# A change to a kernel

A Trainium2 kernel in Tile for eight cores. Each change is traced through the code before it is run; then its result is given, and at the end why.

## The inputs

From the reference program:

~~~python
kernel_name = 'mk_conv_preact_d2_conv_nchw512_r2_324dd7'
~~~

The reference program's inputs, by name, type and shape, before any split over the cores:

~~~text
x: bfloat16 [4, 256, 32, 32]
L0_conv_h_qkv_w: bfloat16 [256, 384]
L0_conv_h_proj_w: bfloat16 [128, 128]
L0_conv_h_proj_b: bfloat16 [128]
L0_conv_l_q_w: bfloat16 [256, 128]
L0_conv_l_kv_w: bfloat16 [256, 256]
L0_conv_l_proj_w: bfloat16 [128, 128]
L0_conv_l_proj_b: bfloat16 [128]
L1_conv_weight: bfloat16 [256, 256, 3, 3]
L1_conv_bias: bfloat16 [256]
L1_conv_mask_weight: bfloat16 [256]
L1_conv_filter: bfloat16 [256, 1]
~~~

## The kernel

This version passes the check below.

~~~python
import numpy as np
import ml_dtypes
from concourse import mybir, bass
from concourse.libnrt import logical_to_physical_core_id, PhysicalAddress
from concourse.kernels.custom_comms.operand import get_peer_info
F32 = mybir.dt.float32
BF = mybir.dt.bfloat16
ALU = mybir.AluOpType
ACT = mybir.ActivationFunctionType
AX = mybir.AxisListType
SCALE = 32 ** (-0.5)
MAGIC = 12582912.0
PX, PY, IX, FL, WS, NT = 0, 32, 64, 80, 82, 84
def input_shard_spec():
    return {
        "x": (("core_a", "core_b"), None, None, None),
        "L1_conv_weight": (("core_a", "core_b", "hbm"), None, None, None),
    }
def _core_table():
    t = np.zeros((2, NT), np.float32)
    for h in range(2):
        t[h, PX:PX + 18] = h * 16 + np.arange(18)
        t[h, PY:PY + 32] = np.arange(32) + 1
        t[h, IX:IX + 16] = h * 16 + np.arange(16) + 1
        t[h, FL] = float(h == 1)
        t[h, FL + 1] = float(h == 0)
        t[h, WS] = 32 * t[h, IX:IX + 16].sum()
        t[h, WS + 1] = 16 * t[h, PY:PY + 32].sum()
    return t
def _core_weights():
    t = np.zeros((2, 128, 2, 4, 2), np.float32)
    p = np.arange(128)
    for h in range(2):
        for k in range(4):
            t[h, :, 0, k, 0] = h * 16 + 2 * (p // 16) + k // 2 + 1
            t[h, :, 0, k, 1] = 2 * (p % 16) + k % 2 + 1
            t[h, :, 1, k, 0] = h * 16 + 4 * k + p // 32 + 1
            t[h, :, 1, k, 1] = p % 32 + 1
    return t.reshape(2, 128, 16).astype(ml_dtypes.bfloat16)
def _const_bf():
    hsel = np.zeros((128, 4), np.float32)
    for p in range(128):
        hsel[p, p // 32] = 1.0
    return np.concatenate([np.eye(128, dtype=np.float32), hsel], 1).astype(ml_dtypes.bfloat16)
def _const_f32():
    g = np.zeros((128, 128), np.float32)
    for p in range(128):
        g[p, (p // 8) * 8:(p // 8) * 8 + 8] = 1.0 / 8192
    return g
def _peer(arm, r):
    base = int(arm.logical) - int(arm.logical) % 8
    return get_peer_info(arm.pa, PhysicalAddress.from_phys(logical_to_physical_core_id(base + r)))
def _to(p):
    return dict(pid=p.peer_pid, routing_id=p.peer_routing_id, dma_engine_mask=p.peer_dma_mask)
def kernel(tc, ins, outs):
    nc = tc.nc
    x, out = ins["x"], outs[0]
    POOL = [mybir.EngineType.Pool]
    ORDERED = {mybir.EngineType.Pool, mybir.EngineType.PE, mybir.EngineType.Activation, mybir.EngineType.DVE, mybir.EngineType.SP}
    bfc = nc.inline_tensor(_const_bf())
    f32c = nc.inline_tensor(_const_f32())
    ctab = nc.inline_tensor(_core_table())
    cwts = nc.inline_tensor(_core_weights())
    with tc.sbuf_pool(name="sb", bufs=1) as sb, \
            tc.psum_pool(name="pbig", bufs=2) as pbig, \
            tc.psum_pool(name="pmm", bufs=4) as pmm:
        def mm():
            return pmm.tile([128, 512], F32, name="mm")
        wt_mine = sb.tile([128, 576], BF, name="wt_mine")
        wt = sb.tile([128, 8, 576], BF, name="wt")
        msg = [sb.tile([128, 68], F32, name=f"msg{i}") for i in range(2)]
        xe = [sb.tile([128, 580], F32, name=f"xe{i}") for i in range(2)]
        recv = [sb.tile([128, 2, 8, 256], BF, name=f"recv{i}") for i in range(2)]
        with tc.collective(replica_groups=[list(range(8))],
                           shared_outs=[wt[:]] + [t[:, 0:68] for t in xe] + [t[:] for t in recv], sems=11) as cc, \
                tc.manual_schedule(engines=ORDERED):
            xf = [sb.tile([128, 1024], BF, name=f"xf{i}") for i in range(2)]
            for ct, q in ((0, nc.sync), (1, nc.scalar)):
                q.dma_start(out=xf[ct][:], in_=x[0, ct * 128:(ct + 1) * 128].rearrange("c h w -> c (h w)"))
            nc.scalar.preload_act_table_set("natural_log_exp_and_others")
            gmat = sb.tile([128, 128], F32, name="gmat")
            nc.sync.dma_start(out=gmat[:], in_=f32c[:])
            half = nc.sync.partition_id() % 2
            cbf = sb.tile([128, 132], BF, name="cbf")
            nc.gpsimd.dma_start(out=cbf[:], in_=bfc[:])
            ident, hsel = cbf[:, 0:128], cbf[:, 128:132]
            wkv = sb.tile([128, 2, 256], BF, name="wkv")
            nc.scalar.dma_start(out=wkv[:], in_=ins["L0_conv_l_kv_w"].rearrange("(t p) c -> p t c", p=128))
            xo = [sb.tile([128, 512], BF, name=f"xo{i}") for i in range(2)]
            for ct in range(2):
                nc.sync.dma_start(out=xo[ct][:].rearrange("p (r c) -> p r c", c=32),
                                  in_=x[0, ct * 128:(ct + 1) * 128, bass.ds(half * 16, 16), :])
            wlq = sb.tile([128, 2, 128], BF, name="wlq")
            nc.scalar.dma_start(out=wlq[:], in_=ins["L0_conv_l_q_w"].rearrange("(t p) c -> p t c", p=128))
            whq = sb.tile([128, 2, 384], BF, name="whq")
            nc.sync.dma_start(out=whq[:], in_=ins["L0_conv_h_qkv_w"].rearrange("(t p) c -> p t c", p=128))
            cw = sb.tile([32, 2304], BF, name="cw")
            nc.gpsimd.dma_start(out=cw[:], in_=ins["L1_conv_weight"].rearrange("o i a b -> o (i a b)"))
            tab = sb.tile([128, NT], F32, name="tab")
            nc.sync.dma_start(out=tab[:], in_=ctab[bass.ds(half, 1), :].to_broadcast([128, NT]))
            wts = sb.tile([128, 2, 4, 2], BF, name="wts")
            nc.sync.dma_start(out=wts[:].rearrange("p a k w -> p (a k w)"), in_=cwts[bass.ds(half, 1)].rearrange("o p f -> p (o f)"))
            wlp = sb.tile([128, 128], BF, name="wlp")
            nc.sync.dma_start(out=wlp[:], in_=ins["L0_conv_l_proj_w"][:, :])
            whp = sb.tile([128, 128], BF, name="whp")
            nc.sync.dma_start(out=whp[:], in_=ins["L0_conv_h_proj_w"].rearrange("(h d) c -> d h c", h=4))
            small = sb.tile([128, 8], BF, name="small")
            for k, nm in ((6, "L0_conv_h_proj_b"), (7, "L0_conv_l_proj_b")):
                nc.sync.dma_start(out=small[:, k:k + 1], in_=ins[nm].rearrange("(p o) -> p o", o=1))
            for k, nm in ((2, "L1_conv_mask_weight"), (0, "L1_conv_bias")):
                nc.gpsimd.dma_start(out=small[:, k:k + 2], in_=ins[nm].rearrange("(t p) -> p t", p=128))
            nc.gpsimd.dma_start(out=small[:, 4:6], in_=ins["L1_conv_filter"].rearrange("(t p) o -> p (t o)", p=128))
            warm = sb.tile([128, 512], BF, name="warm")
            nc.vector.memset(warm[:], 0.0)
            kz = sb.tile([128, 4, 256], BF, name="kz")
            nc.vector.memset(kz[:], 0.0)
            for h in range(4):
                p = (h * 32 + 64) % 128
                nc.vector.memset(kz[p:p + 1, h, :], 1.0)
            xr = [sb.tile([128, 18, 34], BF, name=f"xr{i}") for i in range(2)]
            for ct in range(2):
                nc.vector.memset(xr[ct][:, :, 0:34:33], 0.0)
            eps = sb.tile([128, 1], F32, name="eps")
            nc.vector.memset(eps[:], 1e-5)
            def heat(bank, n):
                for k in range(n):
                    nc.tensor.matmul(bank, lhsT=warm[:, 0:128], rhs=warm[:], start=True, stop=True)
            gps = mm()
            heat(gps[:], 10)
            def rstd(dst, nv):
                nc.scalar.activation(out=dst, in_=nv, func=ACT.Ln, bias=eps[:], scale=-1.0)
                nc.scalar.activation(out=dst, in_=dst, func=ACT.Exp, scale=-0.5)
            me = sb.tile([128, 2, 2], F32, name="me")
            p2 = [sb.tile([128, 16, 16], F32, name=f"p2_{ct}") for ct in range(2)]
            for ct in range(2):
                p1 = sb.tile([128, 16, 32], F32, name=f"p1_{ct}")
                v = xf[ct][:].rearrange("p (a t c) -> p a t c", t=2, c=32)
                nc.vector.tensor_tensor(out=p1[:], in0=v[:, :, 0], in1=v[:, :, 1], op=ALU.add)
                w = p1[:].rearrange("p a (b t) -> p a b t", t=2)
                nc.vector.scalar_tensor_tensor(out=p2[ct][:], in0=w[:, :, :, 0], scalar=1.0, in1=w[:, :, :, 1],
                                               op0=ALU.mult, op1=ALU.add, accum_out=me[:, ct, 0:1])
                sq = sb.tile([128, 1024], BF, name="sq")
                nc.scalar.activation(out=sq[:], in_=xf[ct][:], func=ACT.Square, accum_out=me[:, ct, 1:2])
            nmxw = sb.tile([128, 4, 128], BF, name="nmxw")
            nc.vector.memset(nmxw[:], 0.0)
            onesw = sb.tile([128, 512], BF, name="onesw")
            nc.vector.memset(onesw[:], 1.0)
            nc.tensor.matmul(gps[:, 0:4], lhsT=gmat[:], rhs=me[:].rearrange("p a b -> p (a b)"), start=True, stop=True)
            gm = sb.tile([128, 2, 2], F32, name="gm")
            nc.vector.tensor_copy(out=gm[:], in_=gps[:, 0:4].rearrange("p (a b) -> p a b", b=2))
            rs = sb.tile([128, 2], F32, name="rs")
            nb = sb.tile([128, 2], F32, name="nb")
            nc.vector.tensor_tensor(out=rs[:], in0=gm[:, :, 0], in1=gm[:, :, 0], op=ALU.mult)
            nc.vector.tensor_tensor(out=rs[:], in0=rs[:], in1=gm[:, :, 1], op=ALU.subtract)
            xtp = mm()
            xtb = xtp[:].bitcast(BF)
            for k in range(4):
                nc.tensor.transpose(xtb[:, k * 128:(k + 1) * 128], xo[0][:, k * 128:(k + 1) * 128], ident)
            xt = sb.tile([128, 512], BF, name="xt")
            nc.vector.tensor_copy(out=xt[:], in_=xtb[:, 0:512])
            rstd(rs[:], rs[:])
            rs4 = sb.tile([128, 2], F32, name="rs4")
            nc.vector.scalar_tensor_tensor(out=nb[:], in0=gm[:, :, 0], scalar=-1.0, in1=rs[:], op0=ALU.mult, op1=ALU.mult)
            nc.vector.tensor_scalar(out=rs4[:], in0=rs[:], scalar1=0.25, scalar2=None, op0=ALU.mult)
            wps = pbig.tile([128, 1024], F32, name="big")
            wpb = wps[:].bitcast(BF)
            cwv = cw[:].rearrange("o (i t) -> o i t", t=9)
            for ct in range(2):
                for t in range(9):
                    nc.tensor.transpose(wpb[:, (ct * 9 + t) * 32:(ct * 9 + t + 1) * 32],
                                        cwv[:, ct * 128:(ct + 1) * 128, t], cbf[0:32, 0:32])
            pn = [sb.tile([128, 256], BF, name=f"pn{i}") for i in range(2)]
            xn = [sb.tile([128, 512], BF, name=f"xn{i}") for i in range(2)]
            def par(ap):
                return ap.rearrange("p (a r c) -> p r a c", r=2, c=32)
            for ct in range(2):
                nc.vector.tensor_scalar(out=pn[ct][:], in0=p2[ct][:].rearrange("p a b -> p (a b)"), scalar1=rs4[:, ct:ct + 1],
                                        scalar2=nb[:, ct:ct + 1], op0=ALU.mult, op1=ALU.add)
            nc.scalar.activation(out=xn[1][:].rearrange("p (r a c) -> p r a c", r=2, c=32), in_=par(xo[1][:]),
                                 func=ACT.Identity, scale=rs[:, 1:2], bias=nb[:, 1:2])
            nc.vector.tensor_scalar(out=xn[0][:].rearrange("p (r a c) -> p r a c", r=2, c=32), in0=par(xo[0][:]),
                                    scalar1=rs[:, 0:1], scalar2=nb[:, 0:1], op0=ALU.mult, op1=ALU.add)
            xnv = [xn[ct][:].rearrange("p (r w c) -> p r c w", r=2, c=2) for ct in range(2)]
            kps = [mm(), mm()]
            qps = [mm(), mm()]
            qa = [sb.tile([128, 512], BF, name=f"qa{i}") for i in range(2)]
            heat(kps[0][:], 4)
            for pr in range(2):
                c = slice(pr * 64, pr * 64 + 64)
                for ct in range(2):
                    nc.tensor.matmul(kps[pr][c, 0:256], lhsT=wkv[:, ct, c], rhs=pn[ct][:], start=ct == 0, stop=ct == 1)
            for pr in range(2):
                c = slice(pr * 64, pr * 64 + 64)
                for ct in (1, 0):
                    nc.tensor.matmul(qps[pr][c], lhsT=wlq[:, ct, c], rhs=xn[ct][:], start=ct == 1, stop=ct == 0)
            nc.scalar.copy(out=wt_mine[:], in_=wpb[:, 0:576])
            for h in range(4):
                e_ = nc.scalar.copy if h < 2 else nc.vector.tensor_copy
                e_(out=kz[h * 32:(h + 1) * 32, h, :], in_=kps[h // 2][h * 32:(h + 1) * 32, 0:256])
            nc.scalar.copy(out=qa[0][0:64], in_=qps[0][0:64])
            nc.vector.tensor_copy(out=qa[1][64:128], in_=qps[1][64:128])
            qs = sb.tile([128, 512], BF, name="qs")
            ks = sb.tile([128, 512], BF, name="ks")
            def hproj(j, dst):
                ps = mm()
                for ct in range(2):
                    nc.tensor.matmul(ps[:], lhsT=whq[:, ct, j * 128:(j + 1) * 128], rhs=xnv[ct], start=ct == 0, stop=ct == 1)
                nc.scalar.copy(out=dst[:], in_=ps[:])
            def scores(pr, b2):
                sps = pbig.tile([128, 1024], F32, name="big")
                for b in range(2):
                    for i in range(2):
                        h, blk = pr * 2 + i, b2 * 2 + b
                        nc.tensor.matmul(sps[:, i * 512 + b * 256:i * 512 + (b + 1) * 256],
                                         lhsT=qa[pr][h * 32:(h + 1) * 32, blk * 128:(blk + 1) * 128],
                                         rhs=kz[h * 32:(h + 1) * 32, h, :], start=True, stop=True)
                return sps
            def maxima(pr, b2, sps):
                c = (pr * 64 + 64) % 128
                nc.vector.tensor_reduce(out=nmxw[:, b2 * 2:b2 * 2 + 2, c:c + 64:32].rearrange("p b i -> p i b"),
                                        in_=sps[:].rearrange("p (i b k) -> p i b k", i=2, b=2), axis=AX.X, op=ALU.max, negate=True)
            def maxima_t(pr):
                c = (pr * 64 + 64) % 128
                nt = mm()
                for blk in range(4):
                    nc.tensor.matmul(nt[c:c + 64, blk * 128:(blk + 1) * 128], lhsT=nmxw[:, blk, c:c + 64], rhs=ident,
                                     start=True, stop=True)
                nc.scalar.copy(out=qa[pr][c:c + 64], in_=nt[c:c + 64])
            pt = sb.tile([128, 2, 4, 512], BF, name="pt")
            def probs(h, kb):
                tps = mm()
                nc.tensor.matmul(tps[:], lhsT=kz[:, h, kb * 128:(kb + 1) * 128], rhs=qa[h // 2][:], start=True, stop=True)
                nc.scalar.activation(out=pt[:, kb, h, :], in_=tps[:], func=ACT.Exp, scale=SCALE)
            hproj(0, qs)
            s0 = scores(0, 0)
            s1 = scores(0, 1)
            hproj(1, ks)
            maxima(0, 0, s0)
            maxima(0, 1, s1)
            winc = cc.remote_dma_broadcast_einops(wt[:], wt_mine[:], remote_sem=cc.sems[0], repeat="R p f -> S p R f")
            cc.wait_inc(cc.sems[0], winc, acquire=[wt[:]])
            smf = sb.tile([128, 8], F32, name="smf")
            nc.gpsimd.tensor_copy(out=smf[:], in_=small[:])
            tabm = sb.tile([128, 64], F32, name="tabm")
            nc.gpsimd.tensor_scalar(out=tabm[:], in0=tab[:, 0:64], scalar1=MAGIC, scalar2=None, op0=ALU.add)
            nmw = sb.tile([128, 2], F32, name="nmw")
            nc.gpsimd.tensor_scalar(out=nmw[:], in0=smf[:, 4:6], scalar1=1.0, scalar2=-2.0 / 31, op0=ALU.is_equal, op1=ALU.mult)
            nc.gpsimd.tensor_tensor(out=nmw[:], in0=nmw[:], in1=smf[:, 2:4], op=ALU.mult)
            wc = sb.tile([128, 2, 2, 9, 128], BF, name="wc")
            wr = wt[:].rearrange("p (h r) (c t o) -> p c h t r o", h=2, c=2, t=9)
            for ct in range(2):
                for o in range(2):
                    for r in range(4):
                        nc.gpsimd.tensor_copy(out=wc[:, ct, o, :, r * 32:(r + 1) * 32], in_=wr[:, ct, o, :, r, :])
            prod = sb.tile([128, 4, 4, 128], BF, name="prod")
            nc.vector.tensor_tensor(out=prod[:], in0=qs[:].rearrange("p (n w) -> p n w", n=4).unsqueeze(2).to_broadcast([128, 4, 4, 128]),
                                    in1=ks[:].rearrange("p (m w) -> p m w", m=4).unsqueeze(1).to_broadcast([128, 4, 4, 128]), op=ALU.mult)
            ps = mm()
            for n in range(4):
                for ct in range(2):
                    nc.tensor.matmul(ps[:, n * 128:(n + 1) * 128], lhsT=xnv[ct][:, n // 2, n % 2],
                                     rhs=whq[:, ct, 256:384], start=ct == 0, stop=ct == 1)
            vs = sb.tile([128, 4, 128], BF, name="vs")
            nc.scalar.copy(out=vs[:].rearrange("p m (d h) -> p m d h", h=4),
                           in_=ps[:].rearrange("p (m h d) -> p m d h", m=4, h=4))
            vps = mm()
            for kb in range(2):
                for ct in range(2):
                    nc.tensor.matmul(vps[:, kb * 128:(kb + 1) * 128], lhsT=pn[ct][:, kb * 128:(kb + 1) * 128],
                                     rhs=wkv[:, ct, 128:256], start=ct == 0, stop=ct == 1)
            vl = sb.tile([128, 2, 128], BF, name="vl")
            nc.scalar.copy(out=vl[:].rearrange("p k c -> p (k c)"), in_=vps[:, 0:256])
            s0 = scores(1, 0)
            maxima_t(0)
            scp = mm()
            heat(scp[:], 3)
            probs(0, 0)
            probs(0, 1)
            for n in range(4):
                for m in range(4):
                    nc.tensor.matmul(scp[:, (n * 4 + m) * 4:(n * 4 + m) * 4 + 4], lhsT=prod[:, n, m], rhs=hsel, start=True, stop=True)
            s1 = scores(1, 1)
            maxima(1, 0, s0)
            hm = sb.tile([128, 4, 4], F32, name="hm")
            e = sb.tile([128, 4, 4, 4], F32, name="e")
            a = sb.tile([128, 4, 4, 4], BF, name="a")
            hs = sb.tile([128, 4, 4], F32, name="hs")
            scv = scp[:, 0:64].rearrange("p (n m h) -> p n m h", n=4, m=4)
            nc.vector.tensor_reduce(out=hm[:], in_=scv.rearrange("p n m h -> p n h m"), axis=AX.X, op=ALU.max)
            nc.vector.tensor_tensor(out=e[:], in0=scv, in1=hm[:].unsqueeze(2).to_broadcast([128, 4, 4, 4]), op=ALU.subtract)
            nc.scalar.activation(out=e[:], in_=e[:], func=ACT.Exp, scale=SCALE)
            maxima(1, 1, s1)
            nc.vector.tensor_reduce(out=hs[:], in_=e[:].rearrange("p n m h -> p n h m"), axis=AX.X, op=ALU.add)
            nc.vector.reciprocal(out=hs[:], in_=hs[:])
            nc.vector.tensor_tensor(out=a[:], in0=e[:], in1=hs[:].unsqueeze(2).to_broadcast([128, 4, 4, 4]), op=ALU.mult)
            probs(1, 0)
            probs(1, 1)
            ld = pbig.tile([128, 1024], F32, name="big")
            lo, dn = ld[:, 0:512], ld[:, 512:1024]
            def mix(pr):
                for acc, w in ((dn, lambda h, kb: onesw[:, 0:32]), (lo, lambda h, kb: vl[:, kb, h * 32:(h + 1) * 32])):
                    for kb in range(2):
                        for h in (pr * 2, pr * 2 + 1):
                            nc.tensor.matmul(acc[h * 32:(h + 1) * 32], lhsT=w(h, kb), rhs=pt[:, kb, h], start=kb == 0, stop=kb == 1)
            hpp = mm()
            nc.tensor.matmul(hpp[:], lhsT=ident, rhs=par(xo[0][:]), start=True, stop=False)
            mix(0)
            maxima_t(1)
            cvp = [None, pbig.tile([128, 1024], F32, name="big")]
            idle = cvp[1][:, 512:1024]
            hmp = cvp[1]
            pv = [sb.tile([128, 4, 128], BF, name=f"pv{n}") for n in range(4)]
            htp = mm()
            htv = htp[:].rearrange("p (r w c) -> p r c w", r=2, c=2)
            def hmix(n):
                nc.vector.tensor_tensor(out=pv[n][:].rearrange("p m (d h) -> p m d h", h=4),
                                        in0=vs[:].rearrange("p m (d h) -> p m d h", h=4),
                                        in1=a[:, n].unsqueeze(2).to_broadcast([128, 4, 32, 4]), op=ALU.mult)
                for m in range(4):
                    nc.tensor.matmul(htv[:, n // 2, n % 2], lhsT=pv[n][:, m], rhs=ident, start=m == 0, stop=m == 3)
            hmix(0)
            hmix(1)
            probs(2, 0)
            hmix(2)
            hmix(3)
            hts = sb.tile([128, 512], BF, name="hts")
            nc.scalar.copy(out=hts[:], in_=htp[:])
            probs(2, 1)
            for n in range(4):
                for m in range(4):
                    nc.tensor.matmul(hmp[:, 0:2], lhsT=pv[n][:, m], rhs=wts[:, 0, n], start=n + m == 0, stop=n + m == 6)
            hmo = sb.tile([128, 2], F32, name="hmo")
            nc.tensor.matmul(hpp[:], lhsT=whp[:], rhs=hts[:], start=False, stop=True)
            whpf = sb.tile([128, 128], F32, name="whpf")
            nc.gpsimd.tensor_copy(out=whpf[:], in_=whp[:])
            scr = [sb.tile([128, 3, 512], BF, name=f"scr{ct}") for ct in range(2)]
            xm = sb.tile([128, 2], F32, name="xm")
            tabp = sb.tile([128, 16], F32, name="tabp")
            nc.gpsimd.tensor_copy(out=tabp[:].rearrange("p (r a) -> p r a", r=2), in_=tab[:, IX:IX + 16].rearrange("p (a r) -> p r a", r=2))
            wlpf = sb.tile([128, 128], F32, name="wlpf")
            nc.gpsimd.tensor_copy(out=wlpf[:], in_=wlp[:])
            for k, w in ((0, tab[:, IX:IX + 16].unsqueeze(2)), (1, tab[:, PY:PY + 32].unsqueeze(1))):
                nc.vector.scalar_tensor_tensor(out=scr[1][:, 1 + k].rearrange("p (q c) -> p q c", c=32),
                                               in0=xo[1][:].rearrange("p (q c) -> p q c", c=32), scalar=smf[:, 7:8],
                                               in1=w.to_broadcast([128, 16, 32]), op0=ALU.add, op1=ALU.mult, accum_out=xm[:, k:k + 1])
                if k == 0:
                    nc.vector.tensor_copy(out=hmo[:], in_=hmp[:, 0:2])
            own = [xe[ct][:, 68:580].rearrange("p (q c) -> p q c", c=32) for ct in range(2)]
            def residual(ct, ps):
                nc.scalar.activation(out=own[ct].rearrange("p (a r) c -> p r a c", r=2),
                                     in_=ps[:].rearrange("p (r a c) -> p r a c", r=2, c=32),
                                     func=ACT.Identity, bias=smf[:, 6 + ct:7 + ct], accum_out=msg[ct][:, 0:1])
                nc.gpsimd.tensor_copy(out=msg[ct][:, 4:36], in_=own[ct][:, 15, :])
                nc.gpsimd.tensor_copy(out=msg[ct][:, 36:68], in_=own[ct][:, 0, :])
            def square(ct):
                if ct:
                    nc.scalar.activation(out=scr[ct][:, 0], in_=xe[ct][:, 68:580], func=ACT.Square, accum_out=msg[ct][:, 1:2])
                else:
                    nc.vector.scalar_tensor_tensor(out=scr[ct][:, 0], in0=xe[ct][:, 68:580], scalar=1.0, in1=xe[ct][:, 68:580],
                                                   op0=ALU.mult, op1=ALU.mult, accum_out=msg[ct][:, 1:2])
            def exchange(ct):
                for arm in tc.SwitchCoreId(POOL, n=128):
                    p = _peer(arm, (int(arm.logical) % 8) ^ 1)
                    cc.remote_dma(xe[ct][:, 0:68], msg[ct][:], remote_sem=cc.sems[1 + ct], **_to(p))
                    cc.wait_inc(cc.sems[1 + ct], bin(p.peer_dma_mask).count("1"), acquire=[xe[ct][:, 0:68]])
            residual(0, hpp)
            probs(3, 0)
            for k in range(4):
                nc.tensor.matmul(hmp[:, 4:6], lhsT=xt[:, k * 128:(k + 1) * 128], rhs=wts[:, 1, k], start=k == 0, stop=False)
            nc.tensor.matmul(hmp[:, 4:6], lhsT=whpf[:], rhs=hmo[:], start=False, stop=True)
            nc.vector.scalar_tensor_tensor(out=msg[0][:, 2:4], in0=tab[:, WS:WS + 2], scalar=smf[:, 6:7], in1=hmp[:, 4:6],
                                           op0=ALU.mult, op1=ALU.add)
            square(0)
            exchange(0)
            probs(3, 1)
            lpp = mm()
            nc.tensor.matmul(lpp[:], lhsT=ident, rhs=par(xo[1][:]), start=True, stop=False)
            heat(idle, 2)
            mix(1)
            rl = sb.tile([128, 512], F32, name="rl")
            los = sb.tile([128, 512], BF, name="los")
            gx = [sb.tile([128, 576], F32, name=f"gx{ct}") for ct in range(2)]
            ab = [sb.tile([128, 64], F32, name=f"ab{ct}") for ct in range(2)]
            def mask(ct):
                gp = mm()
                for k, src in enumerate((msg[ct], xe[ct])):
                    nc.tensor.matmul(gp[:, 0:2], lhsT=gmat[:], rhs=src[:, 0:2], start=k == 0, stop=k == 1)
                s = sb.tile([128, 4], F32, name=f"s{ct}")
                nc.vector.tensor_tensor(out=s[:], in0=msg[ct][:, 0:4], in1=xe[ct][:, 0:4], op=ALU.add)
                g = sb.tile([128, 2], F32, name=f"g{ct}")
                nc.vector.tensor_scalar(out=g[:], in0=gp[:, 0:2], scalar1=1.0, scalar2=None, op0=ALU.mult)
                nv = sb.tile([128, 1], F32, name=f"nv{ct}")
                nc.vector.scalar_tensor_tensor(out=nv[:], in0=g[:, 0:1], scalar=g[:, 0:1], in1=g[:, 1:2], op0=ALU.mult, op1=ALU.subtract)
                r = sb.tile([128, 1], F32, name=f"r{ct}")
                n_ = sb.tile([128, 1], F32, name=f"n{ct}")
                rstd(r[:], nv[:])
                z = sb.tile([128, 4], F32, name=f"z{ct}")
                nc.vector.scalar_tensor_tensor(out=z[:, 0:1], in0=g[:, 0:1], scalar=-1024.0, in1=s[:, 0:1], op0=ALU.mult, op1=ALU.add)
                nc.vector.scalar_tensor_tensor(out=z[:, 2:4], in0=g[:, 0:1].to_broadcast([128, 2]), scalar=-16896.0, in1=s[:, 2:4],
                                               op0=ALU.mult, op1=ALU.add)
                yield
                nc.vector.tensor_scalar(out=z[:, 0:1], in0=z[:, 0:1], scalar1=r[:], scalar2=1e-9, op0=ALU.mult, op1=ALU.max)
                nc.vector.scalar_tensor_tensor(out=n_[:], in0=g[:, 0:1], scalar=-1.0, in1=r[:], op0=ALU.mult, op1=ALU.mult)
                nc.vector.tensor_scalar(out=z[:, 2:4], in0=z[:, 2:4], scalar1=r[:], scalar2=None, op0=ALU.mult)
                nc.scalar.activation(out=gx[ct][:, 32:544], in_=xe[ct][:, 68:580], func=ACT.Identity, scale=r[:], bias=n_[:])
                halo = gx[ct][:].rearrange("p (q c) -> p q c", c=32)[:, 0:18:17]
                nc.gpsimd.tensor_scalar(out=halo, in0=xe[ct][:, 4:68].rearrange("p (q c) -> p q c", c=32), scalar1=r[:], scalar2=n_[:],
                                        op0=ALU.mult, op1=ALU.add)
                nc.gpsimd.tensor_tensor(out=halo, in0=halo, in1=tab[:, FL:FL + 2].unsqueeze(2).to_broadcast([128, 2, 32]), op=ALU.mult)
                nc.vector.reciprocal(out=z[:, 0:1], in_=z[:, 0:1])
                yield
                mu = sb.tile([128, 2], F32, name=f"mu{ct}")
                nc.vector.tensor_scalar(out=mu[:], in0=z[:, 2:4], scalar1=z[:, 0:1], scalar2=MAGIC, op0=ALU.mult, op1=ALU.add)
                nc.vector.tensor_scalar(out=mu[:], in0=mu[:], scalar1=MAGIC + 1.0, scalar2=MAGIC + 32.0, op0=ALU.max, op1=ALU.min)
                yield
                nc.vector.tensor_tensor(out=ab[ct][:].rearrange("p (a c) -> p a c", a=2), in0=tabm[:].rearrange("p (a c) -> p a c", a=2),
                                        in1=mu[:].unsqueeze(2).to_broadcast([128, 2, 32]), op=ALU.subtract)
                nc.vector.scalar_tensor_tensor(out=ab[ct][:], in0=ab[ct][:], scalar=-1.0, in1=ab[ct][:], op0=ALU.mult, op1=ALU.max)
                nc.vector.tensor_scalar(out=ab[ct][:], in0=ab[ct][:], scalar1=nmw[:, ct:ct + 1], scalar2=0.5, op0=ALU.mult, op1=ALU.add)
                yield
            mk = [sb.tile([128, 18, 32], F32, name=f"mk{ct}") for ct in range(2)]
            pm = [sb.tile([128, 18, 32], BF, name=f"pm{ct}") for ct in range(2)]
            def outer(ct, lo_, hi, eng):
                n = hi - lo_
                eng.tensor_tensor(out=mk[ct][:, lo_:hi], in0=ab[ct][:, lo_:hi].unsqueeze(2).to_broadcast([128, n, 32]),
                                  in1=ab[ct][:, PY:PY + 32].unsqueeze(1).to_broadcast([128, n, 32]), op=ALU.add)
            def apply(ct, lo_, hi, relu):
                nc.vector.scalar_tensor_tensor(out=pm[ct][:, lo_:hi].rearrange("p q c -> p (q c)"),
                                               in0=mk[ct][:, lo_:hi].rearrange("p q c -> p (q c)"), scalar=-1.0,
                                               in1=gx[ct][:, lo_ * 32:hi * 32], op0=ALU.max, op1=ALU.mult)
                if relu:
                    nc.scalar.activation(out=xr[ct][:, lo_:hi, 1:33], in_=pm[ct][:, lo_:hi], func=ACT.Relu)
                else:
                    nc.vector.tensor_scalar(out=xr[ct][:, lo_:hi, 1:33], in0=pm[ct][:, lo_:hi], scalar1=0.0, scalar2=None, op0=ALU.max)
            def conv(ct, o, ph, taps=range(9)):
                r0, n = ph * 8, 8
                for t in taps:
                    nc.tensor.matmul(cvp[o][:, ph * 512:ph * 512 + 256].rearrange("p (r c) -> p r c", c=32),
                                     lhsT=wc[:, ct, o, t],
                                     rhs=xr[ct][:, r0 + t // 3:r0 + t // 3 + n, t % 3:t % 3 + 32],
                                     start=ct == 0 and t == 0, stop=ct == 1 and t == 8)
            m0, m1 = mask(0), mask(1)
            next(m0)
            nc.scalar.activation(out=rl[:], in_=dn, func=ACT.Ln)
            nc.scalar.activation(out=rl[:], in_=rl[:], func=ACT.Exp, scale=-1.0)
            next(m0)
            nc.vector.tensor_tensor(out=los[:], in0=lo, in1=rl[:], op=ALU.mult)
            cvp[0] = pbig.tile([128, 1024], F32, name="big")
            next(m0)
            lm = sb.tile([128, 2], F32, name="lm")
            heat(idle, 5)
            nc.tensor.matmul(lpp[:], lhsT=wlp[:], rhs=los[:], start=False, stop=True)
            residual(1, lpp)
            next(m0)
            outer(0, 0, 10, nc.gpsimd)
            outer(0, 10, 18, nc.gpsimd)
            for k, w in ((0, tabp[:, 0:16].unsqueeze(2)), (1, tab[:, PY:PY + 32].unsqueeze(1))):
                nc.vector.scalar_tensor_tensor(out=scr[1][:, 1 + k].rearrange("p (q c) -> p q c", c=32),
                                               in0=los[:].rearrange("p (q c) -> p q c", c=32), scalar=1.0,
                                               in1=w.to_broadcast([128, 16, 32]), op0=ALU.mult, op1=ALU.mult, accum_out=lm[:, k:k + 1])
            apply(0, 0, 10, False)
            heat(idle, 4)
            mp = mm()
            nc.tensor.matmul(mp[:, 0:2], lhsT=wlpf[:], rhs=lm[:], start=True, stop=True)
            nc.vector.tensor_tensor(out=msg[1][:, 2:4], in0=mp[:, 0:2], in1=xm[:], op=ALU.add)
            square(1)
            exchange(1)
            heat(idle, 2)
            conv(0, 0, 0)
            apply(0, 10, 18, False)
            next(m1)
            next(m1)
            conv(0, 1, 0)
            conv(0, 0, 1)
            conv(0, 1, 1)
            next(m1)
            next(m1)
            outer(1, 0, 10, nc.vector)
            outer(1, 10, 18, nc.gpsimd)
            apply(1, 0, 10, False)
            apply(1, 10, 18, True)
            fin = sb.tile([128, 2, 2, 256], BF, name="fin")
            pieces = [(ph, o) for ph in range(2) for o in range(2)]
            def store(k, g, eng, kind):
                ph, o = pieces[k]
                for arm in tc.SwitchCoreId(kind, n=128):
                    if int(arm.logical) % 8 == 0:
                        n = 0
                        for s_ in range(4 * g, 4 * g + 4):
                            if s_:
                                src = PhysicalAddress.from_phys(logical_to_physical_core_id(int(arm.logical) + s_))
                                n += bin(get_peer_info(src, arm.pa).peer_dma_mask).count("1")
                        cc.wait_inc(cc.sems[3 + 2 * k + g], n, acquire=[recv[o][:, ph, max(4 * g, 1):4 * g + 4]])
                        for b in range(2 * g, 2 * g + 2):
                            eng.dma_start(out=out[b, o * 128:(o + 1) * 128].rearrange("c (h r) w -> c h (r w)", h=2)[:, :, ph * 256:(ph + 1) * 256],
                                          in_=recv[o][:, ph, 2 * b:2 * b + 2])
            for k, (ph, o) in enumerate(pieces):
                conv(1, o, ph)
                nc.vector.scalar_tensor_tensor(out=fin[:, o, ph], in0=cvp[o][:, ph * 512:ph * 512 + 256], scalar=smf[:, o:o + 1],
                                               in1=xe[o][:, 68 + ph * 256:68 + (ph + 1) * 256], op0=ALU.add, op1=ALU.add)
                nc.scalar.copy(out=recv[o][:, ph, 0], in_=fin[:, o, ph])
                for arm in tc.SwitchCoreId(POOL, n=128):
                    r = int(arm.logical) % 8
                    if r:
                        cc.remote_dma(recv[o][:, ph, r], fin[:, o, ph], remote_sem=cc.sems[3 + 2 * k + r // 4], **_to(_peer(arm, 0)))
                if k > 0:
                    store(k - 1, 1, nc.gpsimd, POOL)
            store(3, 1, nc.gpsimd, POOL)
            for k in range(4):
                store(k, 0, nc.sync, POOL + [mybir.EngineType.SP])
~~~

## The check

Each version is built for the chip and then run in the instruction-level simulator with its race detector on. The run must end, and the outputs must be finite and agree with the reference within bounds. A version can fail by a data race, a semaphore race, a deadlock, NaN or inf, wrong values, a read of memory that it has not written, or a refusal by the build. The simulator fills memory that was never written with NaN and refuses most reads of bytes that still belong to an earlier tile. Tile gives a tile its slot at its first write; tiles of one tag take their slots in the order in which the code first writes them, while other ready work may be reordered; a deadlock over slots is found when the kernel is built.

## Change 1, to the kernel above

~~~diff
--- before.py
+++ after.py
@@ -28,7 +28,7 @@
         t[h, WS + 1] = 16 * t[h, PY:PY + 32].sum()
     return t
 def _core_weights():
-    t = np.zeros((2, 128, 2, 4, 2), np.float32)
+    t = np.zeros((2, 128, 3, 4, 2), np.float32)
     p = np.arange(128)
     for h in range(2):
         for k in range(4):
@@ -36,7 +36,9 @@
             t[h, :, 0, k, 1] = 2 * (p % 16) + k % 2 + 1
             t[h, :, 1, k, 0] = h * 16 + 4 * k + p // 32 + 1
             t[h, :, 1, k, 1] = p % 32 + 1
-    return t.reshape(2, 128, 16).astype(ml_dtypes.bfloat16)
+            t[h, :, 2, k, 0] = h * 16 + 2 * ((k % 2) * 4 + p // 32) + k // 2 + 1
+            t[h, :, 2, k, 1] = p % 32 + 1
+    return t.reshape(2, 128, 24).astype(ml_dtypes.bfloat16)
 def _const_bf():
     hsel = np.zeros((128, 4), np.float32)
     for p in range(128):
@@ -98,7 +100,7 @@
             nc.gpsimd.dma_start(out=cw[:], in_=ins["L1_conv_weight"].rearrange("o i a b -> o (i a b)"))
             tab = sb.tile([128, NT], F32, name="tab")
             nc.sync.dma_start(out=tab[:], in_=ctab[bass.ds(half, 1), :].to_broadcast([128, NT]))
-            wts = sb.tile([128, 2, 4, 2], BF, name="wts")
+            wts = sb.tile([128, 3, 4, 2], BF, name="wts")
             nc.sync.dma_start(out=wts[:].rearrange("p a k w -> p (a k w)"), in_=cwts[bass.ds(half, 1)].rearrange("o p f -> p (o f)"))
             wlp = sb.tile([128, 128], BF, name="wlp")
             nc.sync.dma_start(out=wlp[:], in_=ins["L0_conv_l_proj_w"][:, :])
@@ -120,6 +122,9 @@
             xr = [sb.tile([128, 18, 34], BF, name=f"xr{i}") for i in range(2)]
             for ct in range(2):
                 nc.vector.memset(xr[ct][:, :, 0:34:33], 0.0)
+            eps2 = sb.tile([128, 2], F32, name="eps2")
+            nc.vector.memset(eps2[:], 0.0)
+            nc.vector.memset(eps2[:, 1:2], 1e-5)
             eps = sb.tile([128, 1], F32, name="eps")
             nc.vector.memset(eps[:], 1e-5)
             def heat(bank, n):
@@ -154,10 +159,10 @@
             nc.vector.tensor_tensor(out=rs[:], in0=rs[:], in1=gm[:, :, 1], op=ALU.subtract)
             xtp = mm()
             xtb = xtp[:].bitcast(BF)
-            for k in range(4):
-                nc.tensor.transpose(xtb[:, k * 128:(k + 1) * 128], xo[0][:, k * 128:(k + 1) * 128], ident)
-            xt = sb.tile([128, 512], BF, name="xt")
-            nc.vector.tensor_copy(out=xt[:], in_=xtb[:, 0:512])
+            for k in range(8):
+                nc.tensor.transpose(xtb[:, k * 128:(k + 1) * 128], xo[k // 4][:, k % 4 * 128:(k % 4 + 1) * 128], ident)
+            xt = sb.tile([128, 2, 4, 128], BF, name="xt")
+            nc.vector.tensor_copy(out=xt[:].rearrange("p t k c -> p (t k c)"), in_=xtb[:])
             rstd(rs[:], rs[:])
             rs4 = sb.tile([128, 2], F32, name="rs4")
             nc.vector.scalar_tensor_tensor(out=nb[:], in0=gm[:, :, 0], scalar=-1.0, in1=rs[:], op0=ALU.mult, op1=ALU.mult)
@@ -225,7 +230,7 @@
                 for blk in range(4):
                     nc.tensor.matmul(nt[c:c + 64, blk * 128:(blk + 1) * 128], lhsT=nmxw[:, blk, c:c + 64], rhs=ident,
                                      start=True, stop=True)
-                nc.scalar.copy(out=qa[pr][c:c + 64], in_=nt[c:c + 64])
+                (nc.vector.tensor_copy if pr else nc.scalar.copy)(out=qa[pr][c:c + 64], in_=nt[c:c + 64])
             pt = sb.tile([128, 2, 4, 512], BF, name="pt")
             def probs(h, kb):
                 tps = mm()
@@ -233,10 +238,9 @@
                 nc.scalar.activation(out=pt[:, kb, h, :], in_=tps[:], func=ACT.Exp, scale=SCALE)
             hproj(0, qs)
             s0 = scores(0, 0)
+            hproj(1, ks)
             s1 = scores(0, 1)
-            hproj(1, ks)
             maxima(0, 0, s0)
-            maxima(0, 1, s1)
             winc = cc.remote_dma_broadcast_einops(wt[:], wt_mine[:], remote_sem=cc.sems[0], repeat="R p f -> S p R f")
             cc.wait_inc(cc.sems[0], winc, acquire=[wt[:]])
             smf = sb.tile([128, 8], F32, name="smf")
@@ -246,6 +250,10 @@
             nmw = sb.tile([128, 2], F32, name="nmw")
             nc.gpsimd.tensor_scalar(out=nmw[:], in0=smf[:, 4:6], scalar1=1.0, scalar2=-2.0 / 31, op0=ALU.is_equal, op1=ALU.mult)
             nc.gpsimd.tensor_tensor(out=nmw[:], in0=nmw[:], in1=smf[:, 2:4], op=ALU.mult)
+            whpf = sb.tile([128, 128], F32, name="whpf")
+            nc.gpsimd.tensor_copy(out=whpf[:], in_=whp[:])
+            wlpf = sb.tile([128, 128], F32, name="wlpf")
+            nc.gpsimd.tensor_copy(out=wlpf[:], in_=wlp[:])
             wc = sb.tile([128, 2, 2, 9, 128], BF, name="wc")
             wr = wt[:].rearrange("p (h r) (c t o) -> p c h t r o", h=2, c=2, t=9)
             for ct in range(2):
@@ -255,6 +263,7 @@
             prod = sb.tile([128, 4, 4, 128], BF, name="prod")
             nc.vector.tensor_tensor(out=prod[:], in0=qs[:].rearrange("p (n w) -> p n w", n=4).unsqueeze(2).to_broadcast([128, 4, 4, 128]),
                                     in1=ks[:].rearrange("p (m w) -> p m w", m=4).unsqueeze(1).to_broadcast([128, 4, 4, 128]), op=ALU.mult)
+            maxima(0, 1, s1)
             ps = mm()
             for n in range(4):
                 for ct in range(2):
@@ -271,16 +280,13 @@
             vl = sb.tile([128, 2, 128], BF, name="vl")
             nc.scalar.copy(out=vl[:].rearrange("p k c -> p (k c)"), in_=vps[:, 0:256])
             s0 = scores(1, 0)
-            maxima_t(0)
             scp = mm()
-            heat(scp[:], 3)
-            probs(0, 0)
-            probs(0, 1)
+            heat(scp[:], 4)
             for n in range(4):
                 for m in range(4):
                     nc.tensor.matmul(scp[:, (n * 4 + m) * 4:(n * 4 + m) * 4 + 4], lhsT=prod[:, n, m], rhs=hsel, start=True, stop=True)
+            maxima_t(0)
             s1 = scores(1, 1)
-            maxima(1, 0, s0)
             hm = sb.tile([128, 4, 4], F32, name="hm")
             e = sb.tile([128, 4, 4, 4], F32, name="e")
             a = sb.tile([128, 4, 4, 4], BF, name="a")
@@ -289,7 +295,9 @@
             nc.vector.tensor_reduce(out=hm[:], in_=scv.rearrange("p n m h -> p n h m"), axis=AX.X, op=ALU.max)
             nc.vector.tensor_tensor(out=e[:], in0=scv, in1=hm[:].unsqueeze(2).to_broadcast([128, 4, 4, 4]), op=ALU.subtract)
             nc.scalar.activation(out=e[:], in_=e[:], func=ACT.Exp, scale=SCALE)
-            maxima(1, 1, s1)
+            maxima(1, 0, s0)
+            probs(0, 0)
+            probs(0, 1)
             nc.vector.tensor_reduce(out=hs[:], in_=e[:].rearrange("p n m h -> p n h m"), axis=AX.X, op=ALU.add)
             nc.vector.reciprocal(out=hs[:], in_=hs[:])
             nc.vector.tensor_tensor(out=a[:], in0=e[:], in1=hs[:].unsqueeze(2).to_broadcast([128, 4, 4, 4]), op=ALU.mult)
@@ -302,13 +310,9 @@
                     for kb in range(2):
                         for h in (pr * 2, pr * 2 + 1):
                             nc.tensor.matmul(acc[h * 32:(h + 1) * 32], lhsT=w(h, kb), rhs=pt[:, kb, h], start=kb == 0, stop=kb == 1)
-            hpp = mm()
-            nc.tensor.matmul(hpp[:], lhsT=ident, rhs=par(xo[0][:]), start=True, stop=False)
             mix(0)
-            maxima_t(1)
             cvp = [None, pbig.tile([128, 1024], F32, name="big")]
             idle = cvp[1][:, 512:1024]
-            hmp = cvp[1]
             pv = [sb.tile([128, 4, 128], BF, name=f"pv{n}") for n in range(4)]
             htp = mm()
             htv = htp[:].rearrange("p (r w c) -> p r c w", r=2, c=2)
@@ -318,33 +322,21 @@
                                         in1=a[:, n].unsqueeze(2).to_broadcast([128, 4, 32, 4]), op=ALU.mult)
                 for m in range(4):
                     nc.tensor.matmul(htv[:, n // 2, n % 2], lhsT=pv[n][:, m], rhs=ident, start=m == 0, stop=m == 3)
-            hmix(0)
-            hmix(1)
-            probs(2, 0)
-            hmix(2)
-            hmix(3)
+            for n in range(4):
+                hmix(n)
             hts = sb.tile([128, 512], BF, name="hts")
             nc.scalar.copy(out=hts[:], in_=htp[:])
-            probs(2, 1)
+            maxima(1, 1, s1)
+            hmp = mm()
             for n in range(4):
                 for m in range(4):
                     nc.tensor.matmul(hmp[:, 0:2], lhsT=pv[n][:, m], rhs=wts[:, 0, n], start=n + m == 0, stop=n + m == 6)
             hmo = sb.tile([128, 2], F32, name="hmo")
+            nc.vector.tensor_copy(out=hmo[:], in_=hmp[:, 0:2])
+            hpp = mm()
+            nc.tensor.matmul(hpp[:], lhsT=ident, rhs=par(xo[0][:]), start=True, stop=False)
             nc.tensor.matmul(hpp[:], lhsT=whp[:], rhs=hts[:], start=False, stop=True)
-            whpf = sb.tile([128, 128], F32, name="whpf")
-            nc.gpsimd.tensor_copy(out=whpf[:], in_=whp[:])
-            scr = [sb.tile([128, 3, 512], BF, name=f"scr{ct}") for ct in range(2)]
-            xm = sb.tile([128, 2], F32, name="xm")
-            tabp = sb.tile([128, 16], F32, name="tabp")
-            nc.gpsimd.tensor_copy(out=tabp[:].rearrange("p (r a) -> p r a", r=2), in_=tab[:, IX:IX + 16].rearrange("p (a r) -> p r a", r=2))
-            wlpf = sb.tile([128, 128], F32, name="wlpf")
-            nc.gpsimd.tensor_copy(out=wlpf[:], in_=wlp[:])
-            for k, w in ((0, tab[:, IX:IX + 16].unsqueeze(2)), (1, tab[:, PY:PY + 32].unsqueeze(1))):
-                nc.vector.scalar_tensor_tensor(out=scr[1][:, 1 + k].rearrange("p (q c) -> p q c", c=32),
-                                               in0=xo[1][:].rearrange("p (q c) -> p q c", c=32), scalar=smf[:, 7:8],
-                                               in1=w.to_broadcast([128, 16, 32]), op0=ALU.add, op1=ALU.mult, accum_out=xm[:, k:k + 1])
-                if k == 0:
-                    nc.vector.tensor_copy(out=hmo[:], in_=hmp[:, 0:2])
+            scr = sb.tile([128, 512], BF, name="scr")
             own = [xe[ct][:, 68:580].rearrange("p (q c) -> p q c", c=32) for ct in range(2)]
             def residual(ct, ps):
                 nc.scalar.activation(out=own[ct].rearrange("p (a r) c -> p r a c", r=2),
@@ -353,30 +345,28 @@
                 nc.gpsimd.tensor_copy(out=msg[ct][:, 4:36], in_=own[ct][:, 15, :])
                 nc.gpsimd.tensor_copy(out=msg[ct][:, 36:68], in_=own[ct][:, 0, :])
             def square(ct):
-                if ct:
-                    nc.scalar.activation(out=scr[ct][:, 0], in_=xe[ct][:, 68:580], func=ACT.Square, accum_out=msg[ct][:, 1:2])
-                else:
-                    nc.vector.scalar_tensor_tensor(out=scr[ct][:, 0], in0=xe[ct][:, 68:580], scalar=1.0, in1=xe[ct][:, 68:580],
-                                                   op0=ALU.mult, op1=ALU.mult, accum_out=msg[ct][:, 1:2])
+                nc.scalar.activation(out=scr[:], in_=xe[ct][:, 68:580], func=ACT.Square, accum_out=msg[ct][:, 1:2])
+            def moments(ct, bank, w, sums):
+                for k in range(4):
+                    nc.tensor.matmul(bank[:, 4:6], lhsT=xt[:, ct, k], rhs=wts[:, 1, k], start=k == 0, stop=False)
+                nc.tensor.matmul(bank[:, 4:6], lhsT=w[:], rhs=sums[:], start=False, stop=True)
+                nc.vector.scalar_tensor_tensor(out=msg[ct][:, 2:4], in0=tab[:, WS:WS + 2], scalar=smf[:, 6 + ct:7 + ct], in1=bank[:, 4:6],
+                                               op0=ALU.mult, op1=ALU.add)
             def exchange(ct):
                 for arm in tc.SwitchCoreId(POOL, n=128):
                     p = _peer(arm, (int(arm.logical) % 8) ^ 1)
                     cc.remote_dma(xe[ct][:, 0:68], msg[ct][:], remote_sem=cc.sems[1 + ct], **_to(p))
                     cc.wait_inc(cc.sems[1 + ct], bin(p.peer_dma_mask).count("1"), acquire=[xe[ct][:, 0:68]])
+            maxima_t(1)
             residual(0, hpp)
-            probs(3, 0)
-            for k in range(4):
-                nc.tensor.matmul(hmp[:, 4:6], lhsT=xt[:, k * 128:(k + 1) * 128], rhs=wts[:, 1, k], start=k == 0, stop=False)
-            nc.tensor.matmul(hmp[:, 4:6], lhsT=whpf[:], rhs=hmo[:], start=False, stop=True)
-            nc.vector.scalar_tensor_tensor(out=msg[0][:, 2:4], in0=tab[:, WS:WS + 2], scalar=smf[:, 6:7], in1=hmp[:, 4:6],
-                                           op0=ALU.mult, op1=ALU.add)
+            moments(0, hmp, whpf, hmo)
             square(0)
             exchange(0)
-            probs(3, 1)
+            for h in (2, 3):
+                for kb in range(2):
+                    probs(h, kb)
             lpp = mm()
             nc.tensor.matmul(lpp[:], lhsT=ident, rhs=par(xo[1][:]), start=True, stop=False)
-            heat(idle, 2)
-            mix(1)
             rl = sb.tile([128, 512], F32, name="rl")
             los = sb.tile([128, 512], BF, name="los")
             gx = [sb.tile([128, 576], F32, name=f"gx{ct}") for ct in range(2)]
@@ -387,27 +377,28 @@
                     nc.tensor.matmul(gp[:, 0:2], lhsT=gmat[:], rhs=src[:, 0:2], start=k == 0, stop=k == 1)
                 s = sb.tile([128, 4], F32, name=f"s{ct}")
                 nc.vector.tensor_tensor(out=s[:], in0=msg[ct][:, 0:4], in1=xe[ct][:, 0:4], op=ALU.add)
+                nv = sb.tile([128, 1], F32, name=f"nv{ct}")
+                nc.vector.scalar_tensor_tensor(out=nv[:], in0=gp[:, 0:1], scalar=-1.0, in1=gp[:, 0:1], op0=ALU.mult, op1=ALU.mult)
                 g = sb.tile([128, 2], F32, name=f"g{ct}")
-                nc.vector.tensor_scalar(out=g[:], in0=gp[:, 0:2], scalar1=1.0, scalar2=None, op0=ALU.mult)
-                nv = sb.tile([128, 1], F32, name=f"nv{ct}")
-                nc.vector.scalar_tensor_tensor(out=nv[:], in0=g[:, 0:1], scalar=g[:, 0:1], in1=g[:, 1:2], op0=ALU.mult, op1=ALU.subtract)
+                nc.vector.tensor_tensor(out=g[:], in0=gp[:, 0:2], in1=eps2[:], op=ALU.add)
                 r = sb.tile([128, 1], F32, name=f"r{ct}")
                 n_ = sb.tile([128, 1], F32, name=f"n{ct}")
-                rstd(r[:], nv[:])
+                nc.scalar.activation(out=r[:], in_=g[:, 1:2], func=ACT.Ln, bias=nv[:])
+                nc.scalar.activation(out=r[:], in_=r[:], func=ACT.Exp, scale=-0.5)
                 z = sb.tile([128, 4], F32, name=f"z{ct}")
                 nc.vector.scalar_tensor_tensor(out=z[:, 0:1], in0=g[:, 0:1], scalar=-1024.0, in1=s[:, 0:1], op0=ALU.mult, op1=ALU.add)
                 nc.vector.scalar_tensor_tensor(out=z[:, 2:4], in0=g[:, 0:1].to_broadcast([128, 2]), scalar=-16896.0, in1=s[:, 2:4],
                                                op0=ALU.mult, op1=ALU.add)
                 yield
                 nc.vector.tensor_scalar(out=z[:, 0:1], in0=z[:, 0:1], scalar1=r[:], scalar2=1e-9, op0=ALU.mult, op1=ALU.max)
+                nc.vector.tensor_scalar(out=z[:, 2:4], in0=z[:, 2:4], scalar1=r[:], scalar2=None, op0=ALU.mult)
+                nc.vector.reciprocal(out=z[:, 0:1], in_=z[:, 0:1])
                 nc.vector.scalar_tensor_tensor(out=n_[:], in0=g[:, 0:1], scalar=-1.0, in1=r[:], op0=ALU.mult, op1=ALU.mult)
-                nc.vector.tensor_scalar(out=z[:, 2:4], in0=z[:, 2:4], scalar1=r[:], scalar2=None, op0=ALU.mult)
                 nc.scalar.activation(out=gx[ct][:, 32:544], in_=xe[ct][:, 68:580], func=ACT.Identity, scale=r[:], bias=n_[:])
                 halo = gx[ct][:].rearrange("p (q c) -> p q c", c=32)[:, 0:18:17]
                 nc.gpsimd.tensor_scalar(out=halo, in0=xe[ct][:, 4:68].rearrange("p (q c) -> p q c", c=32), scalar1=r[:], scalar2=n_[:],
                                         op0=ALU.mult, op1=ALU.add)
                 nc.gpsimd.tensor_tensor(out=halo, in0=halo, in1=tab[:, FL:FL + 2].unsqueeze(2).to_broadcast([128, 2, 32]), op=ALU.mult)
-                nc.vector.reciprocal(out=z[:, 0:1], in_=z[:, 0:1])
                 yield
                 mu = sb.tile([128, 2], F32, name=f"mu{ct}")
                 nc.vector.tensor_scalar(out=mu[:], in0=z[:, 2:4], scalar1=z[:, 0:1], scalar2=MAGIC, op0=ALU.mult, op1=ALU.add)
@@ -441,36 +432,41 @@
                                      start=ct == 0 and t == 0, stop=ct == 1 and t == 8)
             m0, m1 = mask(0), mask(1)
             next(m0)
+            mix(1)
+            next(m0)
+            next(m0)
+            next(m0)
             nc.scalar.activation(out=rl[:], in_=dn, func=ACT.Ln)
             nc.scalar.activation(out=rl[:], in_=rl[:], func=ACT.Exp, scale=-1.0)
-            next(m0)
+            outer(0, 0, 10, nc.vector)
+            outer(0, 10, 18, nc.gpsimd)
+            apply(0, 0, 10, False)
             nc.vector.tensor_tensor(out=los[:], in0=lo, in1=rl[:], op=ALU.mult)
             cvp[0] = pbig.tile([128, 1024], F32, name="big")
-            next(m0)
+            heat(idle, 4)
+            nc.tensor.matmul(lpp[:], lhsT=wlp[:], rhs=los[:], start=False, stop=True)
+            ltp = mm()
+            ltb = ltp[:].bitcast(BF)
+            for k in range(4):
+                nc.tensor.transpose(ltb[:, k * 128:(k + 1) * 128], los[:, k * 128:(k + 1) * 128], ident)
+            lt = sb.tile([128, 4, 128], BF, name="lt")
+            nc.vector.tensor_copy(out=lt[:].rearrange("p k c -> p (k c)"), in_=ltb[:, 0:512])
+            residual(1, lpp)
+            square(1)
+            conv(0, 0, 0, range(0, 3))
+            lmp = mm()
+            for k in range(4):
+                nc.tensor.matmul(lmp[:, 0:2], lhsT=lt[:, k], rhs=wts[:, 2, k], start=k == 0, stop=k == 3)
             lm = sb.tile([128, 2], F32, name="lm")
-            heat(idle, 5)
-            nc.tensor.matmul(lpp[:], lhsT=wlp[:], rhs=los[:], start=False, stop=True)
-            residual(1, lpp)
-            next(m0)
-            outer(0, 0, 10, nc.gpsimd)
-            outer(0, 10, 18, nc.gpsimd)
-            for k, w in ((0, tabp[:, 0:16].unsqueeze(2)), (1, tab[:, PY:PY + 32].unsqueeze(1))):
-                nc.vector.scalar_tensor_tensor(out=scr[1][:, 1 + k].rearrange("p (q c) -> p q c", c=32),
-                                               in0=los[:].rearrange("p (q c) -> p q c", c=32), scalar=1.0,
-                                               in1=w.to_broadcast([128, 16, 32]), op0=ALU.mult, op1=ALU.mult, accum_out=lm[:, k:k + 1])
-            apply(0, 0, 10, False)
-            heat(idle, 4)
-            mp = mm()
-            nc.tensor.matmul(mp[:, 0:2], lhsT=wlpf[:], rhs=lm[:], start=True, stop=True)
-            nc.vector.tensor_tensor(out=msg[1][:, 2:4], in0=mp[:, 0:2], in1=xm[:], op=ALU.add)
-            square(1)
+            nc.vector.tensor_copy(out=lm[:], in_=lmp[:, 0:2])
+            apply(0, 10, 18, False)
+            conv(0, 0, 0, range(3, 6))
+            moments(1, lmp, wlpf, lm)
             exchange(1)
-            heat(idle, 2)
-            conv(0, 0, 0)
-            apply(0, 10, 18, False)
+            conv(0, 0, 0, range(6, 9))
+            conv(0, 1, 0)
             next(m1)
             next(m1)
-            conv(0, 1, 0)
             conv(0, 0, 1)
             conv(0, 1, 1)
             next(m1)
~~~

### Trace

1. The diff, hunk by hunk.
- `_core_weights`, `wts`: a third weight plane; 16 columns become 24.
- `eps2` is new, [128, 2] F32.
- `xtp`: eight transposes instead of four; `xt` is [128, 2, 4, 128].
- `maxima_t`: the copy is on VectorE for `pr=1`.
- `hproj(1)`, `maxima`, `scores`, `probs`: reordered; tags "big" (2 slots) and "mm" (4 slots).
- `whpf`, `wlpf` are made earlier; `tabp`, `xm` are gone; `scr` is one tile.
- `hmp` moves from `cvp[1]` to an "mm" tile; `hpp` is written later.
- `square` is always on ScalarE; `moments` is new for both halves.
- `mask`: new arithmetic for `nv`, `g`, `r`.
- Tail: `mix(1)` comes after the first `next(m0)`; `lt`, `ltp`, `lmp` are new; `conv` is split into taps.

2. Weight plane and DMA. `t.reshape(2, 128, 24)` has 3*4*2 = 24 per partition, and `wts` flattens to 24. Plane 2 must match `los`, whose columns are (r a c) with r=2, a=8, c=32. Column k*128+p gives r = k//2, a = (k%2)*4 + p//32, c = p%32, hence image row 2a+r. The new formula is exactly `h * 16 + 2 * ((k % 2) * 4 + p // 32) + k // 2 + 1`. For k=3, p=127: a=7, r=1, local row 15. It matches, and the small integers are exact in bf16.

3. Does the wider transpose overrun its bank? Eight blocks of 128 bf16 are 1024 * 2 = 2048 bytes, one whole "mm" tile. The transpose stores 2-byte elements in aligned pairs with unit step, so each lands at its address. The copy covers `xtb[:]`, all of it written, from `xo[0]` and `xo[1]`. Plane 1's row 4k + p//32 is the natural order of `xo`, right for both.

4. Tag "big" in first-write order: `wps`, scores(0,0), scores(0,1), scores(1,0), scores(1,1), `ld`, `cvp[1]`, `cvp[0]`.
- scores(0,1) needs `wps` free: the `wt_mine` copy is earlier.
- scores(1,0) needs `maxima(0, 0, s0)`, earlier on VectorE.
- scores(1,1) needs `maxima(0, 1, s1)`, which follows `prod`; `prod` needs only `qs`, `ks`.
- `ld` needs `maxima(1, 0, s0)`. It follows the `e` subtraction, which needs `scp`, and those matmuls precede `ld`.
- `cvp[1]` is now first written by `heat(idle, 4)`; it needs `maxima(1, 1, s1)`, much earlier.
- `cvp[0]` is first written by `conv(0, 0, 0, range(0, 3))`; it needs `ld` free after the `los` multiply.
The Python names `s0`, `s1` still hold the right tile at each `maxima`. No cycle.

5. Tag "mm" from `scp`: `scp`, nt(0), probs(0,0), (0,1), (1,0), (1,1), `htp`, `hmp`, `hpp`, nt(1), four probs, `lpp`, gp(0), `ltp`, `lmp`, gp(1). The tightest point is nt(1): `hmp` and `hpp` are live, while `htp` ends with the `hts` copy. During the later probs `hmp` ends at the `moments(0)` read and `hpp` at `residual(0)`. At `lmp`, `lpp` and `ltp` may be live and gp(0) is already read. At most three are held, so a slot always comes free without later work.

6. Does the delayed `mix(1)` close a cycle? TensorE does the gp(0) matmul, which reads `xe[0]` after `exchange(0)`, then `mix(1)`. `exchange(0)` needs `msg[0]`: `residual(0)`, `square(0)` and `moments(0)`, all from earlier matmuls. ScalarE does the mask's Ln, Exp and `gx` before the Ln of `dn`; `dn` needs `mix(1)`, which waits only on gp(0) and the `pt` writes. Each core sends before it needs `mix(1)`. It ends.

7. `moments` accumulates in columns 4:6 of a bank whose columns 0:2 held a finished group. Its `start=k == 0` clears bits, not data (the Trainium skill, PSUM page). For half 0 `hmo`, and for half 1 `lm`, copies columns 0:2, and no matmul adds there again. `whpf` and `wlpf` are written on Pool before use. The VectorE read has one PSUM input, `bank[:, 4:6]`, beside SBUF `tab`. Removed `tabp`, `xm`, `mp` have no remaining reader.

8. Probabilities and shift rows. `maxima_t(0)` fills `qa[0][64:128]` before probs(0,0); `maxima_t(1)` fills `qa[1][0:64]` before probs(2,0). scores(1,*) read `qa[1][64:128]`, a disjoint half. `nmxw` columns 0:64 are completed by `maxima(1, 1, s1)` before `maxima_t(1)` reads them.

9. Mask algebra. `g` is gp + `eps2`: the mean, and E[x²] + 1e-5. `nv` is meant as -mean², and `Ln` with `bias=nv[:]` gives ln(var + eps). Four yields meet four `next` calls for each half. The algebra closes.

10. Is `nv` legal? The line is `in0=gp[:, 0:1], scalar=-1.0, in1=gp[:, 0:1]` on `nc.vector.scalar_tensor_tensor`. `gp` is `mm()`, a PSUM tile, so both tensor inputs lie in PSUM. The PSUM page of the Trainium skill permits a VectorE instruction at most one tensor input from PSUM; given two, the chip reads the second as zeros and reports no error. The exceptions are pointer scalars, which do not count, and two match pairs; this is neither. The removed code staged `gp` into SBUF `g` and formed `nv` from `g`, with `scalar=g[:, 0:1]` a pointer scalar.

11. What follows? If the build enforces the rule, the kernel is refused at this line. If zeros are read, `nv` is 0, the variance lacks its -mean² term, and the size of the error depends on the group means. If the simulator computes both reads plainly, the value is right. The skill does not say which the builder does.

12. Remaining places. conv taps 0 to 2 read `xr[0]` rows 0 to 7, taps 3 to 8 reach row 9, all from `apply(0, 0, 10, False)`. `start` comes at t=0, and other matmuls between the splits use other banks. `scr` is written by ScalarE alone. `los` is whole before its transposes; `lt` reads only the 512 written columns. These close.

13. Forecast. The slots, the exchange and the new moment sums hold. The one fault against a stated rule is the `nv` instruction, present on every schedule. The likeliest meeting is a refusal at build; wrong values from a zero second operand come next, and a pass remains possible if nothing enforces or models the limit.

Verdict before the run: the build refuses it (chance of passing: 40 in 100).

### Result

The version was refused by the build.

~~~text
ValueError: I-774: both tensor inputs of this Vector instruction are in PSUM, and the engine takes the second as zeros. Copy one of them to SBUF first
I-774 was traced at kernel.py:449
~~~

## Trying a fix

Step 10 found this fault. I-774 at kernel.py:449 fits the `nv` instruction, whose `in0` and `in1` are both `gp[:, 0:1]`. A repair can read the mean from SBUF: `g` already stages it there, so `nv` can follow `g`. No other printed Vector instruction pairs two PSUM tensors.

~~~diff
--- before.py
+++ after.py
@@ -378,8 +378,8 @@
                 s = sb.tile([128, 4], F32, name=f"s{ct}")
                 nc.vector.tensor_tensor(out=s[:], in0=msg[ct][:, 0:4], in1=xe[ct][:, 0:4], op=ALU.add)
-                nv = sb.tile([128, 1], F32, name=f"nv{ct}")
-                nc.vector.scalar_tensor_tensor(out=nv[:], in0=gp[:, 0:1], scalar=-1.0, in1=gp[:, 0:1], op0=ALU.mult, op1=ALU.mult)
                 g = sb.tile([128, 2], F32, name=f"g{ct}")
                 nc.vector.tensor_tensor(out=g[:], in0=gp[:, 0:2], in1=eps2[:], op=ALU.add)
+                nv = sb.tile([128, 1], F32, name=f"nv{ct}")
+                nc.vector.scalar_tensor_tensor(out=nv[:], in0=g[:, 0:1], scalar=-1.0, in1=g[:, 0:1], op0=ALU.mult, op1=ALU.mult)
                 r = sb.tile([128, 1], F32, name=f"r{ct}")
                 n_ = sb.tile([128, 1], F32, name=f"n{ct}")
~~~

`g` takes one PSUM input beside `eps2`, and `nv` then reads SBUF only. Column 0 of `eps2` is 0, so `nv` is still minus the squared mean, and the epsilon enters once through column 1. No tile or byte is added, and `gp` has one reader fewer. The remaining risk is a fault that the refusal hid, in the reordered slots or the new moment sums; the recount of both finds none, so a pass is likely. Chance of passing: 87 in 100.

The patched version passed the check.

The run confirms that I-774 was the `nv` line and that the checker finds nothing else in the rest of the change; the patched version was not run on a chip. The patch cures the fault: `nv` now takes its mean from SBUF. It gives up only the independence of `nv` from `g`, two Vector instructions that were already queued one after the other. No other place needs mending.

## Why change 1 failed

The PSUM page of the Trainium skill allows a VectorE instruction at most one tensor input from PSUM, pointer scalars not counted. The kernel before the change kept to it: `g` was copied out of the bank first, and `nv` was then formed from `g` alone. The change turned that order round, so the copy in SBUF came too late to serve `nv`.

On a chip. The build refuses this version, so no program exists and nothing reaches a chip.

The trace in hindsight. Step 10 decided it. The result settles step 11's open question: the build enforces the limit. Step 7's check of `moments` holds, since its only PSUM tensor is `bank[:, 4:6]`.

Step 5's count holds in the order of the code: at its tightest point `hmp`, `hpp` and nt(1) are held, and nt(1) is copied into `qa[1]` before the first of the later probs, which reads `qa[1]`, is written.

Step 6's order and step 4's slot order are borne out as far as the patched version, which keeps them, passed.

To carry over. When a change reorders or folds Vector arithmetic so that a value is read straight from a matmul's PSUM tile, check that each Vector instruction keeps at most one PSUM tensor input, the same slice given twice included.
